# A change to a kernel

A Trainium2 kernel in raw Bass. Each change is traced through the code before it is run; then its result is given, and at the end why.

## The inputs

From the reference program:

~~~python
kernel_name = 'mk_decoder_postln_d1_seqx_r2_d645f7'
~~~

The reference program's inputs, by name, type and shape:

~~~text
x: float32 [32, 100, 512]
ctx_1024: float32 [32, 722, 512]
L0_attn_Wq: float32 [512, 512]
L0_attn_Wk: float32 [512, 512]
L0_attn_Wv: float32 [512, 512]
L0_attn_Wo: float32 [512, 512]
L0_attn_bo: float32 [512]
L0_attn_w: float32 [16]
L0_attn_v: float32 [16]
L0_xattn_Wq: float32 [512, 512]
L0_xattn_bq: float32 [512]
L0_xattn_Wk: float32 [512, 512]
L0_xattn_bk: float32 [512]
L0_xattn_Wv: float32 [512, 512]
L0_xattn_bv: float32 [512]
L0_xattn_Wo: float32 [512, 512]
L0_xattn_bo: float32 [512]
L0_ffn_w_gate: int32 [1536, 512]
L0_ffn_w_up: int32 [1536, 512]
L0_ffn_w_down: int32 [512, 1536]
~~~

## The kernel

This version passes the check below. Parts that the changes do not touch are left out, as marked.

~~~python
from contextlib import ExitStack
import concourse.bass as bass
from concourse import mybir
B, T, S, D, H = 32, 100, 722, 512, 16
HD = D // H
F = 1536
P = 128
KD = D // P
KF = F // P
N = B * T
GT = 640
NG = N // GT
TT = GT // P
HALF = GT // 2
HALF_P = P // 2
QUADS = H // 4
QT = 4 * T
EPS = 1e-5
FSCALE = 1.0 / 127.0
ISQ = float(HD) ** -0.5
# ... lines 21 to 26 stand in the diff
ALU = mybir.AluOpType
ACT = mybir.ActivationFunctionType
AX = mybir.AxisListType
def wait(eng, sem, value):
    if isinstance(value, int) and value <= 0:
        return
    eng.wait_ge(sem, value)
# ... lines 34 to 38 left out
def col(base, width):
    return slice(base, base + width) if isinstance(base, int) else bass.ds(base, width)
def products(pe, out, terms, chunks, lhs, rhs):
    last = None
    for k in range(chunks):
        for n, (a, b) in enumerate(terms):
            last = pe.matmul(out, lhs(a, k), rhs(b, k),
                             start=(k == 0 and n == 0), stop=(k == chunks - 1 and n == len(terms) - 1))
    return last
SPLIT = ((0, 0), (0, 1), (1, 0))
class Split:
    def __init__(self, sb, name, shape):
# ... lines 51 to 70 stand in the diff
        return 16 * ((n - present) // 2 + 1) if n >= present else 0
    def load(sp, which=every):
        for n in which:
# ... lines 74 to 96 stand in the diff
    next_w = raws[0:2]
    HALVES = 2 * KD
    UNITS = 2 * HALVES + TT
    TOTAL = NG * UNITS
# ... lines 101 to 103 left out
    HH = H // 2
# ... lines 105 to 107 left out
    with ExitStack() as ctx, ExitStack() as of_attention, ExitStack() as of_units, ExitStack() as of_outputs:
        def sb(name, shape, dt=F32):
            return of_attention.enter_context(nc.sbuf_tensor("A_" + name, shape, dt))
        def right(held, name, shape, dt=F32):
            return held.enter_context(nc.sbuf_tensor(name, shape, dt, side="right"))
        def unit_sb(name, shape, dt=F32):
            return right(of_units, "A_" + name, shape, dt)
        def out_sb(name, shape, dt=F32):
            return right(of_outputs, "C_" + name, shape, dt)
        def psum(name):
            return ctx.enter_context(nc.psum_tensor("A_" + name, [P, 512], F32))
        staging = [right(ctx, f"wstage{i}", [P, KD, D]) for i in range(2)]
        ident = cross_w("ident", [P, P], F32)
        minus_half = cross_w("minus_half", [P, 1], F32)
        W = [Split(unit_sb, n, [P, KD, D]) for n in ("wq", "wk", "wv")]
        wv_raw = unit_sb("wv_raw", [P, KD, D])
        xraw = unit_sb("xraw", [P, KD, GT])
        xs = [Split(unit_sb, f"x{i}", [P, KD, GT]) for i in range(2)]
# ... lines 126 to 131 left out
        qs = [sb(f"q{i}", [P, QUADS, T]) for i in range(2)]
        ks = [sb(f"k{i}", [P, QUADS, T]) for i in range(2)]
# ... lines 134 to 137 left out
        neg_max = sb("neg_max", [T, 2, H])
        rowsum, inv = sb("rowsum", [T, 2, HH]), sb("inv", [T, 2, HH])
        oo = [sb(f"o{i}", [P, QUADS, T]) for i in range(2)]
        ps_s = ctx.enter_context(nc.psum_tensor("A_ps_s", [P, 4, 512], F32))
# ... lines 142 to 149 left out
        next_loaded, consts = sem("A_next_loaded"), sem("A_consts")
# ... lines 151 to 156 left out
        s_done, rel_done, max_done, sub_done = (sem("A_" + n) for n in ("s_done", "rel_done", "max_done", "sub_done"))
        exp_done, sum_done, inv_done, norm_done = (sem("A_" + n) for n in ("exp_done", "sum_done", "inv_done", "norm_done"))
# ... lines 159 to 162 left out
        def block_of(r):
            h = 0 if r < HALVES else 1
            r -= 0 if h == 0 else HALVES + 2
# ... lines 166 to 168 left out
        def slot(s, i):
            first, last = units_before(s), units_before(s + 1)
            return range(min(first + i, last), min(first + i + 1, last) if i < 3 else last)
        assert units_before(LAST_UNITS) < units_before(LAST_UNITS + 1) == TOTAL
        for s in range(B):
            g, r = divmod(s * T + T - 1, GT)
            assert units_before(s) > UNITS * g + (HALVES - 1 if r < HALF else 2 * HALVES + 1)
            assert units_before(s + 1) > UNITS * g + V_UNIT[r // P]
        bo_b, bq_c = out_sb("bo_b", [P, D]), out_sb("bq_c", [P, KD])
        oraw, os = out_sb("oraw", [P, KD, GT]), Split(out_sb, "o", [P, KD, GT])
        xb = out_sb("xb", [P, TT, D])
        r = [out_sb(f"r{i}", [P, D]) for i in range(2)]
# ... lines 181 to 184 left out
        x1 = out_sb("x1", [P, TT, D])
        x1s = Split(out_sb, "x1s", [P, KD, GT])
        qo = out_sb("qo", [P, KD, GT])
        ints = [out_sb(f"ints{j}", [P, F], I32) for j in range(3)]
# ... lines 189 to 200 stand in the diff
        y_done, r_done, stat_done, mv_done, eps_done = (sem("C_" + n) for n in
                                                        ("y_done", "r_done", "stat_done", "mv_done", "eps_done"))
        rstd_done, x1_done, x1_stored = sem("C_rstd_done"), sem("C_x1_done"), sem("C_x1_stored")
        tx_done, th_done, tl_done = sem("C_t_done"), sem("C_th_done"), sem("C_tl_done")
        q_done, qf_done = sem("C_q_done"), sem("C_qf_done")
# ... lines 206 to 209 left out
        with nc.Block() as block:
            c_load, c_high, c_low = split_weights([r.rearrange("(k p) n -> p k n", p=P) for r in raws], norm_w + cross,
                                                  [t[:, :, :] for t in staging], w_loaded_c, w_high_c, w_low_c, present=2)
            @block.sync
            def _(sp):
                x_cols = xT.rearrange("(k p) t -> p k t", p=P)
                tiled = [d.rearrange("(m p) t -> p m t", p=P) for d in (q_d, k_d, o_d)]
                def load_x(g):
# ... lines 218 to 220 left out
                    sp.dma_start(xraw[:, :, :], x_cols[:, :, col(g * GT, GT)]).then_inc(x_loaded, 16)
                def store_unit(u):
                    g, r = divmod(u, UNITS)
                    if r in V_UNIT:
                        n = TT * g + V_UNIT.index(r)
                        sp.wait_ge(unit_out, u + 1)
                        sp.dma_start(v_d[col(n * P, P), :], v_out[n % V_RING][:, :]).then_inc(v_stored[n % V_RING], 16)
# ... lines 228 to 233 left out
                def load_qk(b):
                    g, r = divmod(b * T + T - 1, GT)
                    wait(sp, s_done, b - 1)
                    for which, dst in ((0, qs), (1, ks)):
                        sp.wait_ge(qk_stored[which][r // HALF], 16 * (g + 1))
                        sp.dma_start(dst[b % 2][:, :, :], tiled[which][:, :, col(b * T, T)]).then_inc(qk_loaded[b % 2], 16)
                def load_v(b):
                    n = (b * T + T - 1) // P
                    wait(sp, pv_done, QUADS * (b - 2))
                    sp.wait_ge(v_stored[n % V_RING], 16 * (n // V_RING + 1))
                    sp.dma_start(vs[b % 3][:, :], v_d[col(b * T, T), :]).then_inc(v_loaded[b % 3], 16)
                def store_o(b):
                    sp.wait_ge(o_done, b + 1)
                    sp.dma_start(tiled[2][:, :, col(b * T, T)], oo[b % 2][:, :, :]).then_inc(o_stored[b % 2], 16)
# ... lines 248 to 281 left out
                sp.dma_start(staging[1][:, :, :], wk.rearrange("(k p) n -> p k n", p=P)).then_inc(w_loaded[1], 16)
# ... lines 283 to 286 left out
                for n, raw in enumerate(next_w):
                    sp.wait_ge(w_low, KD * (n + 1))
                    if n > 0:
                        sp.dma_start(staging[n][:, :, :], raw.rearrange("(k p) n -> p k n", p=P)).then_inc(next_loaded, 16)
                        continue
                    for m in range(4):
                        sp.dma_start(staging[n][HD * m:HD * (m + 1), :, :],
                                     raw[col(m * P, P), :].rearrange("(j d) n -> d j n", j=4)).then_inc(next_loaded, 16)
                stored = 0
                for s in range(B + 2):
# ... lines 297 to 307 left out
                    if s == LAST_UNITS + 1:
# ... lines 309 to 317 left out
                        sp.dma_start(bo_b[:, :], bo.rearrange("(a n) -> a n", a=1).broadcast_to([P, D]))\
                          .then_inc(b_loaded, 16)
                        sp.dma_start(bq_c[:, :], bq).then_inc(b_loaded, 16)
# ... lines 321 to 343 left out
            def _(pool):
# ... lines 345 to 357 left out
                def subtract_max(b, half):
                    pool.wait_ge(max_done, b + 1)
                    part = s_rel[b % 2][:, HH * half:HH * (half + 1), :]
                    pool.tensor_tensor(part, part, neg_max[:, b % 2, HH * half:HH * (half + 1)].unsqueeze(2)
                                       .broadcast_to([T, HH, T]), ALU.add).then_inc(sub_done, 1)
                def normalise(b, half):
                    pool.wait_ge(inv_done, 2 * b + half + 1)
                    part = e[b % 2][:, HH * half:HH * (half + 1), :]
# ... lines 366 to 381 left out
                pool.wait_ge(rhat_step, 2 * QUADS + 1)
# ... lines 383 to 393 left out
                pool.wait_ge(b_loaded, 32)
# ... lines 395 to 406 left out
            def _(act):
                def high_w(n, k):
                    if n == 0:
                        act.wait_ge(wq_loaded[k], 16)
                        tile = slice(k * P, (k + 1) * P)
                        act.activation(W[0][0][:, :, tile], staging[0][:, :, tile], ACT.Copy).then_inc(w_high, 1)
                        return
                    raw = (staging[1], wv_raw)[n - 1]
                    act.wait_ge(w_loaded[n], 16)
                    act.activation(W[n][0][:, k, :], raw[:, k, :], ACT.Copy).then_inc(w_high, 1)
                def table_exp(m):
                    if m == 0:
                        act.wait_ge(rows_loaded, 32)
                        act.activation(ev[:, :], vb[:, :], ACT.Exp).then_inc(arg_exp, 1)
                    act.wait_ge(arg_done, 2 + 4 * (m + 1))
                    heads = rhat[:, 4 * m:4 * m + 4, :]
                    act.activation(heads, heads, ACT.Exp).then_inc(arg_exp, 1)
                def take_unit(u):
                    g, r = divmod(u, UNITS)
                    act.wait_ge(unit_done, u + 1)
                    if r in V_UNIT:
                        n = TT * g + V_UNIT.index(r)
                        wait(act, v_stored[n % V_RING], 16 * (n // V_RING))
                        act.activation(v_out[n % V_RING][:, :], ps_a[u % 2][:, 0:D], ACT.Copy).then_inc(unit_out, 1)
# ... lines 431 to 434 left out
                    act.activation(qk_out[which][h][:, m, :], ps_a[u % 2][:, 0:HALF], ACT.Copy).then_inc(unit_out, 1)
                def exps(b, half):
                    act.wait_ge(sub_done, 2 * b + half + 1)
                    wait(act, t_done, QUADS * (b - 1))
                    part = slice(HH * half, HH * (half + 1))
                    act.activation(e[b % 2][:, part, :], s_rel[b % 2][:, part, :], ACT.Exp).then_inc(exp_done, 1)
                def take_transposed(b, bank):
                    quad = QUADS * b + bank
                    act.wait_ge(t_done, quad + 1)
                    wait(act, pv_done, quad - 1)
                    act.activation(pT[bank % 2][:, :, :], ps_t[0:T, 0:QT].rearrange("p (m t) -> p m t", m=4),
                                   ACT.Copy).then_inc(pT_done, 1)
                def take_result(b):
                    act.wait_ge(pv_done, QUADS * (b + 1))
                    wait(act, o_stored[b % 2], 16 * (b // 2))
                    act.activation(oo[b % 2][:, :, :], ps_o[:, 0:QT].rearrange("p (m t) -> p m t", m=QUADS),
                                   ACT.Copy).then_inc(o_done, 1)
                def high_o(g, i):
                    cols = slice(i * P, (i + 1) * P)
                    act.wait_ge(o_loaded, 16 * (g + 1))
                    wait(act, y_done, TT * (g - 1) + i + 1)
                    act.activation(os[0][:, :, cols], oraw[:, :, cols], ACT.Copy).then_inc(o_high, 1)
                def high_x1(g, i):
                    n = TT * g + i
                    act.wait_ge(tx_done, n + 1)
                    wait(act, q_done, QU * g)
                    act.activation(x1s[0][:, :, i * P:(i + 1) * P],
                                   ps_tx[n % 2].rearrange("p (k c) -> p k c", k=KD), ACT.Copy).then_inc(th_done, 1)
                act.wait_ge(first_loaded[0], 16)
                for k in range(KD):
                    act.activation(xs[0][0][:, k, 0:HALF], xraw[:, k, 0:HALF], ACT.Copy).then_inc(first_high, 1)
# ... lines 466 to 499 left out
                for g in range(NG):
# ... lines 501 to 503 left out
                        for i in range(TT):
                            high_o(g + 2, i)
                    if g == 0:
# ... lines 507 to 513 stand in the diff
                    for k in range(KD):
                        dve.wait_ge(w_high, KD * n + k + 1)
                        if n == 0:
                            dve.wait_ge(wq_loaded[k], 16)
                            tile = slice(k * P, (k + 1) * P)
                            dve.tensor_tensor(W[0][1][:, :, tile], staging[0][:, :, tile],
                                              W[0][0][:, :, tile].bitcast(F32), ALU.subtract).then_inc(w_low, 1)
                            continue
                        raw = (staging[1], wv_raw)[n - 1]
                        dve.wait_ge(w_loaded[n], 16)
                        dve.tensor_tensor(W[n][1][:, k, :], raw[:, k, :], W[n][0][:, k, :].bitcast(F32),
                                          ALU.subtract).then_inc(w_low, 1)
                def table_arguments(m):
                    if m == 0:
                        dve.wait_ge(rows_loaded, 32)
                        dve.wait_ge(consts, 1)
# ... lines 530 to 536 left out
                def table_rest(m):
                    heads, done = rhat[:, 4 * m:4 * m + 4, :], 2 * m
# ... lines 539 to 544 left out
                    dve.wait_ge(rhat_step, done + 2)
                    for i in range(4):
                        h = 4 * i + m
                        last = dve.tensor_scalar(rhat[:, 4 * m + i, :], rhat[:, 4 * m + i, :], ev[:, h:h + 1], None, ALU.mult)
                    last.then_inc(rhat_step, 1)
                def scale_max(b):
                    dve.wait_ge(s_done, b + 1)
                    wait(dve, exp_done, 2 * (b - 1))
# ... lines 553 to 557 left out
                    dve.tensor_reduce(neg_max[:, b % 2, :], s_rel[b % 2][:, :, :], AX.X, ALU.max, negate=True)\
                       .then_inc(max_done, 1)
                def invert_sums(b, half):
                    n = 2 * b + half
                    dve.wait_ge(exp_done, n + 1)
# ... lines 563 to 566 left out
                    dve.reciprocal(inv[:, half, :], rowsum[:, half, :]).then_inc(inv_done, 1)
                def low_o(g, i):
                    cols = slice(i * P, (i + 1) * P)
                    dve.wait_ge(o_high, TT * g + i + 1)
                    dve.wait_ge(o_loaded, 16 * (g + 1))
                    dve.tensor_tensor(os[1][:, :, cols], oraw[:, :, cols], os[0][:, :, cols].bitcast(F32),
                                      ALU.subtract).then_inc(o_low, 1)
                def normalise(n):
# ... lines 575 to 577 left out
                    dve.tensor_scalar(x1[:, n % TT, :], r[n % 2][:, :], mv[n % 2][:, 0:1], rstd[n % 2][:, 0:1],
                                      ALU.subtract, ALU.mult).then_inc(x1_done, 1)
# ... lines 580 to 615 left out
                def scale_q(g):
                    for u in range(QU):
                        n = QU * g + u
                        dve.wait_ge(q_done, n + 1)
# ... lines 620 to 628 left out
                for k in range(KD):
                    dve.wait_ge(first_high, k + 1)
                    dve.tensor_tensor(xs[0][1][:, k, 0:HALF], xraw[:, k, 0:HALF], xs[0][0][:, k, 0:HALF].bitcast(F32),
                                      ALU.subtract).then_inc(first_low, 1)
                low_w(0)
                low_w(1)
                for m in range(QUADS):
                    table_arguments(m)
                low_w(2)
                for m in range(QUADS):
# ... lines 639 to 654 left out
                dve.wait_ge(b_loaded, 32)
                for g in range(NG):
                    for i in range(TT):
                        low_x1(g, i)
                        if g + 1 < NG:
                            norm_tile(g + 1, i)
# ... lines 661 to 667 stand in the diff
                    g, r = divmod(u, UNITS)
                    x, out = xs[g % 2], ps_a[u % 2]
                    wait(pe, unit_out, u - 1)
                    if g == 0:
# ... lines 672 to 676 left out
                    if r in V_UNIT:
                        i = V_UNIT.index(r)
                        pe.wait_ge(w_low, 3 * KD)
                        products(pe, out[:, 0:D], SPLIT, KD,
                                 lambda a, k: x[a][:, k, i * P:(i + 1) * P],
                                 lambda a, k: W[2][a][:, k, :]).then_inc(unit_done, 1)
# ... lines 683 to 685 left out
                    products(pe, out[:, 0:HALF], SPLIT, KD,
                             lambda a, k: W[which][a][:, k, m * P:(m + 1) * P],
                             lambda a, k: x[a][:, k, h * HALF:(h + 1) * HALF]).then_inc(unit_done, 1)
                def scores(b):
                    pe.wait_ge(qk_loaded[b % 2], 32 * (b // 2 + 1))
                    wait(pe, rel_done, b)
                    for m in range(QUADS):
                        for j in range(4):
                            r = slice(HD * j, HD * (j + 1))
                            last = pe.matmul(ps_s[0:T, j, m * T:(m + 1) * T], qs[b % 2][r, m, :], ks[b % 2][r, m, :],
                                             start=True, stop=True, tile_position=(HD * j, 0))
                    last.then_inc(s_done, 1)
                def transposes(b, bank):
                    pe.wait_ge(norm_done, 2 * b + bank // 2 + 1)
                    wait(pe, pT_done, QUADS * b + bank)
                    for m in range(4):
                        last = pe.transpose(ps_t[0:T, m * T:(m + 1) * T], e[b % 2][:, 4 * bank + m, :], ident[0:T, 0:T])
                    last.then_inc(t_done, 1)
                def weighted_sum(b, bank):
# ... lines 705 to 707 left out
                    pe.wait_ge(pT_done, QUADS * b + bank + 1)
                    for m in range(4):
                        c = (4 * m + bank) * HD
                        last = pe.matmul(ps_o[HD * m:HD * (m + 1), bank * T:(bank + 1) * T], vs[b % 3][:, c:c + HD],
                                         pT[bank % 2][:, m, :], start=True, stop=True, tile_position=(0, HD * m))
                    last.then_inc(pv_done, 1)
# ... lines 714 to 720 left out
                def transpose_x1(g, i):
# ... lines 722 to 724 left out
                    for k in range(KD):
                        last = pe.transpose(ps_tx[n % 2][:, k * P:(k + 1) * P], x1[:, i, k * P:(k + 1) * P],
                                            ident[:, :])
                    last.then_inc(tx_done, 1)
                def project_q(g):
                    pe.wait_ge(tl_done, TT * (g + 1))
                    for u in range(QU):
                        n, m, h = QU * g + u, u // 2, u % 2
                        wait(pe, qf_done, n - 3)
                        products(pe, ps_q[u % 4][:, 0:HALF], SPLIT, KD,
                                 lambda a, k: norm_w[1][a][:, k, m * P:(m + 1) * P],
                                 lambda b, k: x1s[b][:, k, h * HALF:(h + 1) * HALF]).then_inc(q_done, 1)
                def between(s, i):
                    if s == B + 1 and i > 1:
                        if i == 2:
                            pe.wait_ge(w_low_c, KD)
# ... lines 741 to 747 left out
                pe.wait_ge(consts, 3)
                for s in range(B + 2):
                    b = s - 2
                    for i in range(4):
# ... lines 752 to 759 left out
                        if i == 2:
                            if s < B:
                                scores(s)
# ... lines 763 to 769 left out
                pe.wait_ge(pT_done, QUADS * B)
                pe.wait_ge(o_done, B)
                for g in range(NG):
# ... lines 773 to 776 left out
                    if g == 0:
                        pe.wait_ge(w_low_c, 2 * KD)
                    project_q(g)
    return cross
# ... lines 781 to 796 stand in the diff
        def sb(name, shape, dt=F32):
            return ctx.enter_context(nc.sbuf_tensor("D_" + name, shape, dt))
        def psum(name):
# ... lines 800 to 816 stand in the diff
        first_loaded = [sem(f"D_first_loaded{k}") for k in range(KD)]
        c_high, c_low = sem("D_c_high"), sem("D_c_low")
# ... lines 819 to 831 stand in the diff
            return moved[quad % QUADS]
        unit_at, sum_at, piece_at, queries_at = {}, {}, {}, {}
        for b in range(B):
            for u in range(KU):
                unit_at.setdefault(PAIRS * (b - 1) + u + 2, []).append(("k", b, u))
            for i in range(ST):
# ... lines 838 to 845 stand in the diff
        for s in unit_at:
            unit_at[s].sort()
        every_step = range(FIRST, STEPS + SUM_AFTER)
        turn, unit_count, before = {}, {}, []
        for s in every_step:
            for item in ([("o", sum_at[s], 0)] if s in sum_at else []) + unit_at.get(s, []):
                turn[item] = len(before)
                before.append(item)
                if item[0] != "o":
                    unit_count[item] = len(unit_count) + 1
        def bank(*item):
            return ps_p[turn[item] % 2]
        def wait_bank(pe, *item):
# ... lines 859 to 861 left out
            if kind == "k":
                pe.wait_ge(k_done, KU * b + n + 1)
# ... lines 864 to 867 left out
        with nc.Block() as block:
            spare = vs[1][:, :, :].rearrange("p a n -> p (a n)")
            first_raw = [craw[0][:, :], craw[1][:, :], spare[:, 0:S], spare[:, S:2 * S]]
            assert 2 * S <= (ST - 1) * D
            @block.sync
# ... lines 873 to 887 stand in the diff
                def move(quad):
                    sp.wait_ge(turn_done, 4 * quad + 4)
                    wait(sp, pv_done, quad - 1)
                    for d in range(1, BLOCKS):
                        for a in (0, 2, 1, 3):
                            j = (a + d) % BLOCKS
                            sp.dma_start(pT[quad % 2][32 * j:32 * (j + 1), a, :, :],
# ... lines 895 to 904 stand in the diff
                    load_ctx(1, k)
                for b in range(B):
                    if b + 1 < B:
                        load_q(b + 1)
                    if b > 0:
                        move(QUADS * b - 1)
# ... lines 911 to 913 left out
                    move(QUADS * b)
                    if b > 0:
                        store(b - 1)
                    move(QUADS * b + 1)
# ... lines 918 to 920 left out
                    move(QUADS * b + 2)
                move(QUADS * B - 1)
# ... lines 923 to 926 left out
            def _(pool):
                def normalise_first(s):
                    pool.wait_ge(inv_done, 2 * s + 1)
# ... lines 930 to 939 stand in the diff
                        wait(pool, u_done, max((unit_count[i] for i in unit_count if i[1] == b - 2), default=0))
                    wait_apart(pool, c_loaded[k % 2], 32 * (b - 1) + 16 * (k // 2) + 16, passed)
                    pool.tensor_copy(cs[b % 2][0][:, k, :], craw[k % 2][:, :]).then_inc(c_high, 1)
                    pool.wait_ge(c_high, KD * b + k + 1)
                    pool.tensor_tensor(cs[b % 2][1][:, k, :], craw[k % 2][:, :],
                                       cs[b % 2][0][:, k, :].bitcast(F32), ALU.subtract).then_inc(c_low, 1)
                for i in range(2):
# ... lines 947 to 968 stand in the diff
                    if i == 0:
# ... lines 970 to 979 stand in the diff
                    head = e[s % 2][:, 1, 0:S]
                    act.activation(head, head, ACT.Copy, scale=inv[:, 2 * (s % 2) + 1:2 * (s % 2) + 2])\
                       .then_inc(norm_done[1], 1)
                def move_diagonal(s):
                    quad = s // 2 - 1
                    act.wait_ge(turn_done, 4 * quad + 4)
                    wait(act, pv_done, quad - 1)
                    for a in ((0, 2), (1, 3))[s % 2]:
                        rows = slice(32 * a, 32 * (a + 1))
                        act.dma_start(pT[quad % 2][rows, a, :, :], turned[quad % 2][rows, a, :, :])\
                           .then_inc(moved_sem(quad), 16)
# ... lines 991 to 998 stand in the diff
                        continue
                    if s >= 0:
                        exps(2 * s)
                        exps(2 * s + 1)
                    for kind, b, n in unit_at.get(s, []):
# ... lines 1004 to 1007 left out
                    for kind, b, n in unit_at.get(s, []):
                        if kind == "v":
                            take_values(b, n)
                    if s > 1:
                        move_diagonal(s)
# ... lines 1013 to 1021 stand in the diff
                    wait(dve, norm_done[n % 2], n // 2 - 1)
                    dve.reciprocal(inv[:, n % 4:n % 4 + 1], rowsum[:, n % 4:n % 4 + 1]).then_inc(inv_done, 1)
                def turn_blocks(s, h):
                    quad = s // 2
                    dve.wait_ge(norm_done[h], s + 1)
                    if quad > 1:
                        dve.wait_ge(moved_sem(quad - 2), moved_count(quad - 2))
                    dve.transpose(turned[quad % 2][:, :, 2 * (s % 2) + h, :].rearrange("p j (t r) -> p t j r", r=32),
                                  e[s % 2][:, h, :].rearrange("p (t j r) -> p t j r", j=BLOCKS, r=32))\
                       .then_inc(turn_done, 1)
                def take_result(quad):
                    b, m = quad // QUADS, quad % QUADS
                    dve.wait_ge(pv_done, quad + 1)
                    if m == 0:
# ... lines 1036 to 1048 stand in the diff
                        maximum(2 * s + 1)
                    if s in sum_at:
                        take_result(sum_at[s])
                    for h in range(2):
                        if 0 < s <= STEPS:
                            turn_blocks(s - 1, h)
                        if s < STEPS:
                            inverse(2 * s + h)
# ... lines 1057 to 1091 stand in the diff
                    if m == 0:
                        pe.wait_ge(v_done, ST * (b + 1))
                    wait_bank(pe, "o", quad, 0)
                    out = bank("o", quad, 0)
                    for i in range(ST):
                        for j in range(4):
                            c = m * P + j * HD
                            last = pe.matmul(out[HD * j:HD * (j + 1), 0:T], vs[b % 2][:, i, c:c + HD],
# ... lines 1100 to 1109 stand in the diff
                        if kind == "k":
                            keys_unit(b, n)
                        else:
                            values_unit(b, n)
def phase_feed_forward(nc, sem, passed, o_d, x1_d, wo, bo, w_gate, w_up, w_down, biggest, out):
    PIECES = 3 * KD
    SLOTS = 4
    with ExitStack() as ctx:
        def sb(name, shape, dt=F32):
            return ctx.enter_context(nc.sbuf_tensor("E_" + name, shape, dt))
        def psum(name):
            return ctx.enter_context(nc.psum_tensor("E_" + name, [P, 512], F32))
        with nc.sbuf_tensor("E_w_f32", [P, PIECES, F], F32) as w_f32:
            pass
        w_f32r = sb("w_f32r", [P, PIECES, F], F32R)
        with nc.sbuf_tensor("E_below", [P, 2 * KF * GT - SLOTS * F], F32):
            with nc.sbuf_tensor("E_w_int", [P, SLOTS, F], I32) as w_int:
                pass
        hs = Split(sb, "hidden", [P, KF, GT])
        wos = Split(sb, "wo", [P, KD, D])
        acts = Split(sb, "acts", [P, KD, GT])
        oraw = sb("oraw", [P, KD, GT])
        x2 = sb("x2", [P, TT, D])
        x1b = [sb(f"x1b{i}", [P, D]) for i in range(2)]
        bo_b = sb("bo_b", [P, D])
        gated = [sb(f"gated{i}", [P, HALF]) for i in range(2)]
        r = {n: sb("r_" + n, [P, D]) for n in "ab"}
# ... lines 1137 to 1151 left out
        b_loaded, consts = sem("E_b_loaded"), sem("E_consts")
# ... lines 1153 to 1182 left out
        with nc.Block() as block:
            @block.sync
            def _(sp):
                o_rows = o_d.rearrange("(k p) t -> p k t", p=P)
                def load_o(g):
                    if later(g):
                        sp.wait_ge(o_low, KD * g)
                    sp.dma_start(oraw[:, :, :], o_rows[:, :, col(g * GT, GT)]).then_inc(o_loaded, 16)
# ... lines 1191 to 1205 left out
                sp.dma_start(bo_b[:, :], bo.rearrange("(a n) -> a n", a=1).broadcast_to([P, D])).then_inc(b_loaded, 16)
# ... lines 1207 to 1232 left out
            def _(pool):
                pool.memset(minus_half[:, :], -0.5).then_inc(consts, 1)
                pool.memset(ident[:, :], 0.0).then_inc(consts, 1)
                pool.wait_ge(consts, 2)
# ... lines 1237 to 1247 left out
                def low_h(g):
                    for u in range(HU):
# ... lines 1250 to 1252 left out
                        cols = slice(h * HALF, (h + 1) * HALF)
# ... lines 1254 to 1410 left out
            def _(pe):
# ... lines 1412 to 1418 left out
                def transpose_x2(g, i):
# ... lines 1420 to 1422 left out
                    for k in range(KD):
                        last = pe.transpose(ps_t[i % 2][:, k * P:(k + 1) * P], x2[:, i, k * P:(k + 1) * P],
                                            ident[:, :])
                    last.then_inc(t_done, 1)
                def feed_forward(w, view):
                    both = ((0, 0), (0, 1))
                    def gate_and_up(g):
                        for u in range(HU):
# ... lines 1431 to 1436 left out
                            for ps, first in ((ps_g, 0), (ps_u, KD)):
                                last = products(pe, ps[u % 2][:, 0:HALF], both, KD,
# ... lines 1439 to 1478 left out
def build_decoder(nc, x, xT, ctxT, a_wq, a_wk, a_wv, a_wo, a_bo, a_w, a_v,
                  x_wq, x_bq, x_wk, x_bk, x_wv, x_bv, x_wo, x_bo, w_gate, w_up, w_down, out):
    with ExitStack() as ctx:
        def sem(name):
            return ctx.enter_context(nc.semaphore(name))
# ... lines 1484 to 1488 left out
        cq_d, co_d = dram("cross_q", [D, N]), dram("cross_o", [D, N])
        biggest = ctx.enter_context(nc.sbuf_tensor("biggest", [P, 3], F32))
        with ExitStack() as outer:
            def cross_w(name, shape, dt):
                return outer.enter_context(nc.sbuf_tensor(name, shape, dt))
# ... lines 1494 to 1527 left out
~~~

## The check

Each version is built for the chip and then run in the instruction-level simulator with its race detector on. The run must end, and the outputs must be finite and agree with the reference within bounds. A version can fail by a data race, a semaphore race, a deadlock, NaN or inf, wrong values, a read of memory that it has not written, or a refusal by the build. The simulator fills memory that was never written with NaN and refuses most reads of bytes that still belong to an earlier tile.

## Change 1, to the kernel above

~~~diff
--- before.py
+++ after.py
@@ -21,6 +21,7 @@
 EXACT = 4096.0
 MASK = 2.0 ** 100
 FLOOR = 2.0 ** -90
+FAR = -3.0e38
 F32 = mybir.dt.float32
 F32R = mybir.dt.float32r
 I32 = mybir.dt.int32
@@ -51,20 +52,6 @@
         self.parts = [sb(name + "_high", shape, F32R), sb(name + "_low", shape, F32R)]
     def __getitem__(self, part):
         return self.parts[part]
-class WrappedSplit:
-    def __init__(self, sb, name):
-        self.parts = [sb(name + "_high", [P, KD, KD, P + HALF_P], F32R),
-                      sb(name + "_low", [P, KD, KD, P + HALF_P], F32R)]
-    def __getitem__(self, part):
-        return self.parts[part]
-def wrap_high(act, target, sem_high, done, sem_wrapped):
-    act.wait_ge(sem_high, done)
-    for k in range(KD):
-        act.activation(target[0][:, k, :, P:], target[0][:, k, :, 0:HALF_P].bitcast(F32), ACT.Copy).then_inc(sem_wrapped, 1)
-def wrap_low(dve, target, sem_low, done, sem_wrapped):
-    dve.wait_ge(sem_low, done)
-    for k in range(KD):
-        dve.tensor_copy(target[1][:, k, :, P:], target[1][:, k, :, 0:HALF_P].bitcast(F32)).then_inc(sem_wrapped, 1)
 def split_weights(raws, targets, staging, sem_loaded, sem_high, sem_low, present=0):
     every = range(len(raws))
     def loaded(n):
@@ -74,23 +61,18 @@
             wait(sp, sem_high, KD * (n - 1))
             wait(sp, sem_low, KD * (n - 1))
             sp.dma_start(staging[n % 2], raws[n]).then_inc(sem_loaded[n % 2], 16)
-    def chunk(tile, k):
-        return tile[:, k, :] if len(tile.shape) == 3 else tile[:, k, :, 0:P]
-    def raw(n, k):
-        rows = staging[n % 2][:, k, :]
-        return rows if len(targets[n][0].shape) == 3 else rows.rearrange("p (m c) -> p m c", c=P)
     def high(act, which=every, chunks=range(KD)):
         for n in which:
             for k in chunks:
                 wait(act, sem_loaded[n % 2], loaded(n))
-                act.activation(chunk(targets[n][0], k), raw(n, k), ACT.Copy).then_inc(sem_high, 1)
+                act.activation(targets[n][0][:, k, :], staging[n % 2][:, k, :], ACT.Copy).then_inc(sem_high, 1)
     def low(dve, which=every, chunks=range(KD)):
         for n in which:
             for k in chunks:
                 wait(dve, sem_high, KD * n + k + 1)
                 wait(dve, sem_loaded[n % 2], loaded(n))
-                dve.tensor_tensor(chunk(targets[n][1], k), raw(n, k),
-                                  chunk(targets[n][0], k).bitcast(F32), ALU.subtract).then_inc(sem_low, 1)
+                dve.tensor_tensor(targets[n][1][:, k, :], staging[n % 2][:, k, :],
+                                  targets[n][0][:, k, :].bitcast(F32), ALU.subtract).then_inc(sem_low, 1)
     return load, high, low
 def phase_self_attention(nc, sem, passed, xT, wq, wk, wv, w, v, q_d, k_d, v_d, o_d, x, bo, bq, x1_d, cq_d, raws, cross_w,
                          w_gate, w_up, w_down, biggest):
@@ -189,12 +171,12 @@
         piece_max = out_sb("piece_max", [P, 3])
         norm_w = [Split(lambda n, shape, dt: right(of_outputs, n, shape, dt), n, [P, KD, D]) for n in ("self_wo", "cross_wq")]
         of_attention.close()
-        cross = [WrappedSplit(cross_w, "cross_wk"), Split(cross_w, "cross_wv", [P, KD, D])]
+        cross = [Split(cross_w, n, [P, KD, D]) for n in ("cross_wk", "cross_wv")]
         ps_y, ps_tx = ps_a, [ps_s[:, 0, :], ps_s[:, 1, :]]
         ps_q = [ps_s[:, 2, :], ps_s[:, 3, :], ps_t[:, :], ps_o[:, :]]
         b_loaded = sem("C_b_loaded")
         w_loaded_c = [sem("C_w_loaded0"), sem("C_w_loaded1")]
-        w_high_c, w_low_c, w_wrapped = sem("C_w_high"), sem("C_w_low"), sem("C_w_wrapped")
+        w_high_c, w_low_c = sem("C_w_high"), sem("C_w_low")
         o_loaded = sem("C_o_loaded")
         o_high, o_low = sem("C_o_high"), sem("C_o_low")
         xb_loaded, xb_done = sem("C_x_loaded"), sem("C_xb_done")
@@ -507,7 +489,6 @@
                         act.wait_ge(b_freed, 1)
                         act.wait_ge(pv_done, QUADS * B)
                         c_high(act, [2, 3])
-                        wrap_high(act, cross[0], w_high_c, 3 * KD, w_wrapped)
             @block.vector
             def _(dve):
                 def low_w(n):
@@ -661,7 +642,6 @@
                     scale_q(g)
                     if g == 0:
                         c_low(dve, [2, 3])
-                        wrap_low(dve, cross[0], w_low_c, 3 * KD, w_wrapped)
             @block.tensor
             def _(pe):
                 def unit(u):
@@ -781,16 +761,19 @@
 def phase_cross_attention(nc, sem, passed, ctxT, cq_d, W, bk, bv, o_d):
     ST = -(-S // P)
     LAST = S - (ST - 1) * P
-    SH = S // 2
-    KN = SH + 1
+    PARTS = 3
+    PART = -(-S // PARTS)
+    BANK_HALF = 256
+    HALVES = ((0, 362), (362, S))
     PAIRS = H // 2
     KU = 2 * QUADS
     BLOCKS = P // 32
     QB = T // BLOCKS
     RUN = ST * 32
     STEPS = PAIRS * B
-    SUM_AFTER = 5
-    V_STEP = (4, 6, 7, 8, 10, 11)
+    SUM_AFTER = 6
+    V_STEP = (5, 6, 7, 9, 10, 11)
+    QUERY_STEP = (2, 4, 6, 7)
     PIECE_STEP = (4, 5, 7, 8)
     FIRST = -6
     with ExitStack() as ctx:
@@ -800,17 +783,18 @@
             return ctx.enter_context(nc.psum_tensor("D_" + name, [P, 512], F32))
         craw = [sb(f"craw{i}", [P, S]) for i in range(2)]
         cs = [Split(sb, f"ctx{i}", [P, KD, S]) for i in range(2)]
-        ks = sb("keys", [P, QUADS, 2, KN])
+        ks = sb("keys", [P, QUADS, S])
         vs = [sb(f"values{i}", [P, ST, D]) for i in range(2)]
-        qraw = sb("qraw", [P, PAIRS, T])
-        qs = sb("queries", [P, PAIRS, BLOCKS, 32])
+        qraw = sb("qraw", [P, QUADS, T])
+        qs = sb("queries", [P, QUADS, BLOCKS, 32])
         e = [sb(f"e{i}", [P, 2, ST * P]) for i in range(2)]
         turned = [sb(f"turned{i}", [P, BLOCKS, 4, RUN]) for i in range(2)]
         pT = [sb(f"pT{i}", [P, BLOCKS, 4, RUN]) for i in range(2)]
         oo = [sb(f"o{i}", [P, QUADS, T]) for i in range(2)]
-        bk_c, bv_c = [sb(f"bk_c{i}", [P, KD]) for i in range(2)], sb("bv_c", [P, KD])
+        bk_c, bv_c = sb("bk_c", [P, KD]), sb("bv_c", [P, KD])
         neg_max, rowsum, inv = (sb(n, [P, 4]) for n in ("neg_max", "rowsum", "inv"))
-        ps_s = [ctx.enter_context(nc.psum_tensor(f"D_ps_s{i}", [P, 1024], F32)) for i in range(3)]
+        ps_s = ctx.enter_context(nc.psum_tensor("D_ps_s", [P, 4 * PARTS * BANK_HALF], F32))
+        of_head = ps_s[:, :].rearrange("p (h a c) -> p h a c", h=4, a=PARTS)
         ps_p = [psum(f"ps_p{i}") for i in range(2)]
         b_loaded, consts = sem("D_b_loaded"), sem("D_consts")
         c_loaded = [sem("D_c_loaded0"), sem("D_c_loaded1")]
@@ -819,13 +803,14 @@
         q_loaded, q_done = sem("D_q_loaded"), sem("D_q_done")
         u_done, k_done, v_done = sem("D_u_done"), sem("D_k_done"), sem("D_v_done")
         s_done, max_done, exp_done = sem("D_s_done"), sem("D_max_done"), sem("D_exp_done")
+        left_bank = sem("D_left_bank")
         inv_done, turn_done = sem("D_inv_done"), sem("D_turn_done")
         norm_done = [sem("D_norm_done0"), sem("D_norm_done1")]
         moved = [sem(f"D_moved{m}") for m in range(QUADS)]
         pv_done, o_done = sem("D_pv_done"), sem("D_o_done")
         stored = [sem("D_stored0"), sem("D_stored1")]
-        def both_banks(n):
-            return ps_s[n % 3][:, :].rearrange("p (a c) -> p a c", a=2)[:, :, 0:SH]
+        def parts_of(n):
+            return of_head[:, n % 4, :, 0:PART]
         def moved_count(quad):
             return 16 * BLOCKS * BLOCKS * (quad // QUADS + 1)
         def moved_sem(quad):
@@ -838,8 +823,7 @@
                 unit_at.setdefault(PAIRS * (b - 1) + V_STEP[i], []).append(("v", b, i))
             for m in range(QUADS):
                 sum_at[PAIRS * b + 2 * m + SUM_AFTER] = QUADS * b + m
-            for i in range(PAIRS):
-                queries_at.setdefault(PAIRS * (b - 1) + min(i + 2, PAIRS - 1), []).append((b, i))
+                queries_at[PAIRS * (b - 1) + QUERY_STEP[m]] = (b, m)
             for k in range(KD):
                 if b > 0:
                     piece_at.setdefault(PAIRS * (b - 2) + PIECE_STEP[k], []).append((b, k))
@@ -873,15 +857,13 @@
             def _(sp):
                 c_rows = ctxT.rearrange("b (k p) t -> b p k t", p=P)
                 o_rows = o_d.rearrange("(m p) t -> p m t", p=P)
-                q_rows = cq_d.rearrange("(g r) t -> r g t", r=HALF_P)
+                q_rows = cq_d.rearrange("(m p) t -> p m t", p=P)
                 def load_ctx(b, k):
                     wait(sp, c_low, KD * b + k - 1)
                     sp.dma_start(craw[k % 2][:, :], c_rows[b, :, k, :]).then_inc(c_loaded[k % 2], 16)
                 def load_q(b):
-                    wait(sp, q_done, PAIRS * b)
-                    for c in range(2):
-                        sp.dma_start(qraw[HALF_P * c:HALF_P * (c + 1), :, :], q_rows[:, :, col(b * T, T)])\
-                          .then_inc(q_loaded, 16)
+                    wait(sp, q_done, QUADS * b)
+                    sp.dma_start(qraw[:, :, :], q_rows[:, :, col(b * T, T)]).then_inc(q_loaded, 16)
                 def store(b):
                     sp.wait_ge(o_done, QUADS * (b + 1))
                     sp.dma_start(o_rows[:, :, col(b * T, T)], oo[b % 2][:, :, :]).then_inc(stored[b % 2], 16)
@@ -895,10 +877,7 @@
                                          turned[quad % 2][32 * a:32 * (a + 1), j, :, :]).then_inc(moved_sem(quad), 16)
                 for k in range(KD):
                     sp.dma_start(first_raw[k], c_rows[0, :, k, :]).then_inc(first_loaded[k], 16)
-                sp.dma_start(bk_c[0][:, :], bk).then_inc(b_loaded, 16)
-                for c in range(2):
-                    sp.dma_start(bk_c[1][HALF_P * c:HALF_P * (c + 1), :], bk[HALF_P * (1 - c):HALF_P * (2 - c), :])\
-                      .then_inc(b_loaded, 16)
+                sp.dma_start(bk_c[:, :], bk).then_inc(b_loaded, 16)
                 sp.dma_start(bv_c[:, :], bv).then_inc(b_loaded, 16)
                 load_q(0)
                 for k in range(KD):
@@ -930,10 +909,10 @@
                     head = e[s % 2][:, 0, 0:S]
                     pool.tensor_scalar(head, head, inv[:, 2 * (s % 2):2 * (s % 2) + 1], None, ALU.mult)\
                         .then_inc(norm_done[0], 1)
-                def block_queries(b, i):
-                    pool.wait_ge(q_loaded, 32 * (b + 1))
-                    wait(pool, s_done, PAIRS * (b - 1) + i + 1)
-                    pool.tensor_copy(qs[:, i, :, 0:QB], qraw[:, i, :].rearrange("p (a q) -> p a q", a=BLOCKS))\
+                def block_queries(b, m):
+                    pool.wait_ge(q_loaded, 16 * (b + 1))
+                    wait(pool, s_done, QUADS * (b - 1) + m + 1)
+                    pool.tensor_copy(qs[:, m, :, 0:QB], qraw[:, m, :].rearrange("p (a q) -> p a q", a=BLOCKS))\
                         .then_inc(q_done, 1)
                 def split_piece(b, k):
                     if k == 0:
@@ -947,22 +926,23 @@
                     pool.memset(e[i][:, :, S:ST * P], 0.0).then_inc(consts, 1)
                     pool.memset(vs[i][:, ST - 1, :], 0.0).then_inc(consts, 1)
                 pool.memset(qs[:, :, :, :], 0.0).then_inc(consts, 1)
-                pool.wait_ge(consts, 5)
+                pool.wait_ge(consts, 6)
                 pool.wait_ge(c_low, KD)
                 for s in range(-PAIRS, STEPS):
                     if s >= 0:
                         normalise_first(s)
-                    for b, i in queries_at.get(s, []):
-                        block_queries(b, i)
+                    if s in queries_at:
+                        block_queries(*queries_at[s])
                     for b, k in piece_at.get(s, []):
                         split_piece(b, k)
             @block.scalar
             def _(act):
                 def take_keys(b, u):
+                    m, (first, end) = u // 2, HALVES[u % 2]
                     act.wait_ge(u_done, unit_count["k", b, u])
-                    wait(act, s_done, PAIRS * (b - 1) + u // 2 * 2 + 2)
-                    act.activation(ks[:, u // 2, u % 2, :], bank("k", b, u)[:, 0:KN], ACT.Identity,
-                                   bias=bk_c[u % 2][:, u // 2:u // 2 + 1]).then_inc(k_done, 1)
+                    wait(act, s_done, QUADS * (b - 1) + m + 1)
+                    act.activation(ks[:, m, first:end], bank("k", b, u)[:, 0:end - first], ACT.Identity,
+                                   bias=bk_c[:, m:m + 1]).then_inc(k_done, 1)
                 def take_values(b, i):
                     rows = P if i < ST - 1 else LAST
                     act.wait_ge(u_done, unit_count["v", b, i])
@@ -970,10 +950,10 @@
                         wait(act, pv_done, QUADS * (b - 1))
                     act.activation(vs[b % 2][0:rows, i, :], bank("v", b, i)[0:rows, 0:D], ACT.Copy).then_inc(v_done, 1)
                 def exps(n):
-                    act.wait_ge(max_done, n + 1)
+                    act.wait_ge(max_done, 2 * (n // 2) + 2)
                     wait(act, turn_done, 2 * (n // 2) - 2)
-                    act.activation(e[n // 2 % 2][:, n % 2, 0:S].rearrange("p (a b) -> p a b", a=2), both_banks(n),
-                                   ACT.Exp, bias=neg_max[:, n % 4:n % 4 + 1],
+                    act.activation(e[n // 2 % 2][:, n % 2, 0:PARTS * PART].rearrange("p (a c) -> p a c", a=PARTS),
+                                   parts_of(n), ACT.Exp, bias=neg_max[:, n % 4:n % 4 + 1],
                                    accum_out=rowsum[:, n % 4:n % 4 + 1]).then_inc(exp_done, 1)
                 def normalise_second(s):
                     act.wait_ge(inv_done, 2 * s + 2)
@@ -991,8 +971,8 @@
                 for k in range(KD):
                     act.wait_ge(first_loaded[k], 16)
                     act.activation(cs[0][0][:, k, :], first_raw[k], ACT.Copy).then_inc(c_high, 1)
-                act.wait_ge(consts, 5)
-                act.wait_ge(b_loaded, 64)
+                act.wait_ge(consts, 6)
+                act.wait_ge(b_loaded, 32)
                 for s in range(FIRST, STEPS + 2):
                     if s >= STEPS:
                         move_diagonal(s)
@@ -1013,9 +993,9 @@
             @block.vector
             def _(dve):
                 def maximum(n):
-                    dve.wait_ge(s_done, n // 2 + 1)
+                    dve.wait_ge(s_done, n // 4 + 1)
                     wait(dve, exp_done, n - 3)
-                    dve.tensor_reduce(neg_max[:, n % 4:n % 4 + 1], both_banks(n), AX.XY, ALU.max, negate=True)\
+                    dve.tensor_reduce(neg_max[:, n % 4:n % 4 + 1], parts_of(n), AX.XY, ALU.max, negate=True)\
                        .then_inc(max_done, 1)
                 def inverse(n):
                     dve.wait_ge(exp_done, n + 1)
@@ -1036,13 +1016,14 @@
                         wait(dve, stored[b % 2], 16 * (b // 2))
                     dve.tensor_scalar(oo[b % 2][:, m, :], bank("o", quad, 0)[:, 0:T], bv_c[:, m:m + 1], None, ALU.add)\
                        .then_inc(o_done, 1)
+                dve.memset(of_head[:, :, PARTS - 1, PART - 1:PART], FAR).then_inc(consts, 1)
                 for k in range(KD):
                     dve.wait_ge(c_high, k + 1)
                     dve.wait_ge(first_loaded[k], 16)
                     dve.tensor_tensor(cs[0][1][:, k, :], first_raw[k], cs[0][0][:, k, :].bitcast(F32),
                                       ALU.subtract).then_inc(c_low, 1)
-                dve.wait_ge(b_loaded, 64)
-                dve.wait_ge(consts, 5)
+                dve.wait_ge(b_loaded, 32)
+                dve.wait_ge(consts, 6)
                 for s in range(STEPS + SUM_AFTER):
                     if s < STEPS:
                         maximum(2 * s)
@@ -1057,35 +1038,40 @@
             @block.tensor
             def _(pe):
                 def keys_unit(b, u):
-                    m, half = u // 2, u % 2
-                    cols = slice(half * HALF_P, half * HALF_P + P)
-                    keys = slice(0, KN) if half == 0 else slice(S - KN, S)
+                    m, (first, end) = u // 2, HALVES[u % 2]
                     if u == 0:
                         pe.wait_ge(c_low, KD * (b + 1))
                     wait_bank(pe, "k", b, u)
-                    products(pe, bank("k", b, u)[:, 0:KN], SPLIT, KD,
-                             lambda a, k: W[0][a][:, k, m, cols],
-                             lambda a, k: cs[b % 2][a][:, k, keys]).then_inc(u_done, 1)
+                    products(pe, bank("k", b, u)[:, 0:end - first], SPLIT, KD,
+                             lambda a, k: W[0][a][:, k, m * P:(m + 1) * P],
+                             lambda a, k: cs[b % 2][a][:, k, first:end]).then_inc(u_done, 1)
                 def values_unit(b, i):
                     rows = P if i < ST - 1 else LAST
                     wait_bank(pe, "v", b, i)
                     products(pe, bank("v", b, i)[0:rows, 0:D], SPLIT, KD,
                              lambda a, k: cs[b % 2][a][:, k, i * P:i * P + rows],
                              lambda a, k: W[1][a][:, k, :]).then_inc(u_done, 1)
-                def scores(s):
-                    b, i = s // PAIRS, s % PAIRS
-                    m = i // 2
-                    pe.wait_ge(q_done, s + 1)
+                def scores(quad):
+                    b, m = quad // QUADS, quad % QUADS
+                    pe.wait_ge(q_done, quad + 1)
                     pe.wait_ge(k_done, KU * b + 2 * m + 2)
-                    wait(pe, exp_done, 2 * s - 1)
-                    for half in range(2):
-                        for j in range(2):
-                            r = HD * (2 * ((i + half) % 2) + j)
-                            last = pe.matmul(ps_s[(2 * s + j) % 3][:, 512 * half:512 * half + SH],
-                                             qs[r:r + HD, i, :, :].rearrange("p a q -> p (a q)"),
-                                             ks[r:r + HD, m, half, half:half + SH],
-                                             start=True, stop=True, tile_position=(r, 0))
-                    last.then_inc(s_done, 1)
+                    wait(pe, exp_done, 4 * quad)
+                    def part(j, a):
+                        first, end = a * PART, min(a * PART + PART, S)
+                        rows = slice(HD * j, HD * (j + 1))
+                        return pe.matmul(of_head[:, j, a, 0:end - first],
+                                         qs[rows, m, :, :].rearrange("p a q -> p (a q)"), ks[rows, m, first:end],
+                                         start=True, stop=True, tile_position=(HD * j, 0))
+                    part(0, 0)
+                    part(1, 0).then_inc(left_bank, 1)
+                    part(2, 0)
+                    part(3, 0).then_inc(left_bank, 1)
+                    for j in range(4):
+                        part(j, 1)
+                    pe.wait_ge(left_bank, 2 * (quad + 1))
+                    for j in range(3):
+                        part(j, 2)
+                    part(3, 2).then_inc(s_done, 1)
                 def weighted_sum(quad):
                     b, m = quad // QUADS, quad % QUADS
                     pe.wait_ge(moved_sem(quad), moved_count(quad))
@@ -1100,10 +1086,10 @@
                                              pT[quad % 2][:, :, j, 32 * i:32 * i + QB],
                                              start=(i == 0), stop=(i == ST - 1), tile_position=(0, HD * j))
                     last.then_inc(pv_done, 1)
-                pe.wait_ge(consts, 5)
+                pe.wait_ge(consts, 6)
                 for s in every_step:
-                    if 0 <= s < STEPS:
-                        scores(s)
+                    if 0 <= s < STEPS and s % 2 == 0:
+                        scores(s // 2)
                     if s in sum_at:
                         weighted_sum(sum_at[s])
                     for kind, b, n in unit_at.get(s, []):
~~~

### Trace

1. The hunks, in order.
- `FAR = -3.0e38` is added.
- `WrappedSplit`, `wrap_high` and `wrap_low` go, and `split_weights` addresses 3-D tiles directly.
- `cross[0]` becomes a plain `Split` of [P, 4, 512]; `w_wrapped` and its two calls go.
- Cross attention constants: `PARTS`, `PART`, `BANK_HALF`, `HALVES`, `SUM_AFTER` 6, `V_STEP`, `QUERY_STEP`.
- Tiles: `ks`, `qraw`, `qs`, `bk_c` are reshaped; one `ps_s` of 3072 floats replaces three of 1024; `left_bank` is new.
- `queries_at` holds one query per key; `load_q` is one DMA; `b_loaded` totals 32.
- Pool, ACT, DVE: `consts` is 6, `take_keys`, `exps` and `maximum` change, and a DVE memset of PSUM is added.
- PE: `keys_unit` uses halves, and `scores` takes a quad of four heads.

2. Weights. Is anything left that waits for the wrap? The printed users of `w_wrapped` were the two removed calls. `keys_unit` now reads `W[0][a][:, k, m * P:(m + 1) * P]`, all 512 columns of which `c_high`/`c_low` write. Each cross_wk part shrinks from 12288 to 8192 bytes per partition, so the cross tiles occupy less of the freed attention area, still after `act.wait_ge(pv_done, QUADS * B)`. `ks` goes from 2896 to 2888 floats, `qraw` halves, so space falls.

3. PSUM layout. Head h, part a starts at float (3h+a)*256. Six banks plus two `ps_p` banks make eight. Head 0 holds bank 0 and the first half of bank 1; head 1 the second half of bank 1 and bank 2; head 2 bank 3 and half of 4; head 3 half of 4 and bank 5. `PART` is 241, and the last part of a head has 722-482 = 240 columns. No output crosses a bank.

4. Do two row tiles write one bank at once? The Trainium skill's PSUM page makes that a collision that software must exclude. Shared banks are 1, with (1,0) and (0,2), and 4, with (3,0) and (2,2). `part(1, 0)` and `part(3, 0)` each increment `left_bank`; `pe.wait_ge(left_bank, 2 * (quad + 1))` stands before every `part(j, 2)`. For quad 0 the value is 2, for quad 127 it is 256, both reachable only when each increment has arrived. Parts (j,0) and (j,1) use banks 0,1,3,4 and 0,2,3,5; the repeated banks 0 and 3 have the same row tile. Part (1,2) shares bank 2 only with (1,1), and (3,2) bank 5 only with (3,1). The suspicion closes.

5. Does one increment on `part(3, 2)` cover the quad? The Trainium skill's TensorE page says matmuls start and complete in program order, so the last completion covers the eleven earlier parts.

6. Do ACT and DVE meet in a bank? Heads 0 and 1 share bank 1. `exps` now waits `max_done >= 2 * (n // 2) + 2`: for n=0 both maxima of the pair. The next maxima, n=2 and 3, use banks 3 to 5 while ACT reads 0 to 2. Maximum 4 needs `s_done` 2, and `scores(1)` waits `exp_done >= 4`. PE therefore rewrites a bank only after all four exps, each of which followed its maxima. That orders all three engines.

7. The 723rd column. `parts_of(n)` reads 3*241 columns, and column 240 of part 2 is not written by any matmul. Who writes it? The DVE memset on `of_head[:, :, 2, 240:241]`, fp32 into PSUM, legal for DVE, on all 128 partitions. PE, ACT and DVE wait `consts` 6 before using it. Could `start=True` in the same bank destroy it? The PSUM page says first_mm clears bits, not data, and unwritten bytes keep their values, readable by VectorE and ScalarE. Thus FAR lasts across quads. Exp of -3e38 plus a finite bias is 0; it adds 0 to `rowsum` and writes 0 to `e` column 722, inside the 768 columns and already zero. Scores of padded query rows are 0, giving finite sums of 722.

8. `consts`: Pool gives four memsets plus `qs`, 5; DVE gives 1. Every wait is for the total 6, so the arrival order is immaterial. The DVE memset precedes any DVE wait, so no cycle arises.

9. Heads and operands. Quad m, rows 32j hold head 4m+j in both `qs` (from `(m p) t`) and `ks`. Maximum and exp use n = 4*quad+j, with e slot n//2 % 2 and half n % 2, matching `turn_blocks` and value columns `m * P + j * HD`. Key units are 362 and 360 columns, adjacent, covering 0 to 722, each below 512.

10. Query loop. Batch 0 copies run at Pool steps -6, -4, -2, -1. `load_q(1)` waits `q_done` 4, and Pool waits `q_loaded` 32 for batch 1. At Pool step 2, query (1,0) waits `s_done` 1, issued at PE step 0. At step 7, (1,3) waits 4, issued at PE step 6. Last batch behaves alike; keys are distinct, so no dictionary entry is lost.

11. Keys. `take_keys(b, 2m)` sits at ACT step 8(b-1)+2m+2 and waits for scores (b-1,m) at PE step 8(b-1)+2m. Scores (b,m) come at 8b+2m, after `k_done` from ACT step 8(b-1)+2m+3. Neither a stale read nor a cycle.

12. `SUM_AFTER` 6. Sum of quad q is at PE step 2q+6. `move_diagonal` at ACT steps 2q+2 and 2q+3 waits `pv_done >= q-1`, reached at PE step 2q+2. PE there first waits for exps of ACT step 2q+1, already earlier in ACT's order. `take_values(b, 0)` at step 8(b-1)+5 waits `pv_done` 4(b-1), produced at PE step 8(b-1)+4. Would the old step 4 matter? The new 5 keeps it strictly later.

13. Sync queue. `store(b-1)` waits `o_done` 4b, DVE step 8b+4; the following `move(4b+1)` needs turns of the same step 8b+4, and its consumer is PE step 8b+8. The last sum is at `STEPS`+4, inside `STEPS + SUM_AFTER`; ACT ends at `STEPS`+1, the last diagonal. The load lines between moves are left out; batch pieces keep their steps 8b+4 to 8b+8, and batch b value units end at 8b+3, before `split_piece` reuses `cs`. No cycle follows from the printed lines.

14. Nothing followed to a failure. The riskiest new access is the shared bank 1 or 4 between row tiles, closed by `pe.wait_ge(left_bank, 2 * (quad + 1))`; next is the FAR column, closed by its memset and `consts` 6. The forecast is that the version passes, with remaining doubt on unprinted waits.

Verdict before the run: it passes the check (chance of passing: 84 in 100).

### Result

The version passed the check. It also gave the right result on a Trainium2 chip.

## Why change 1 passed

A near version failed with a semaphore race:

~~~text
SemaphoreRace: Pool (I-10273) waits for semaphore $183 D_consts >= 5, which can be met by Pool (I-10266) (incremented it to 1), Pool (I-10267) (incremented it to 2), DVE (I-16067) (incremented it to 3), Pool (I-10268) (incremented it to 4), Pool (I-10269) (incremented it to 5) and also by Pool (I-10266) (incremented it to 1), Pool (I-10267) (incremented it to 2), Pool (I-10268) (incremented it to 4), Pool (I-10269) (incremented it to 5), Pool (I-10270) (incremented it to 6): on hardware the wait may pass after either.
~~~

From that version to this one:

~~~diff
--- before.py
+++ after.py
@@ -804,4 +804,5 @@
         u_done, k_done, v_done = sem("D_u_done"), sem("D_k_done"), sem("D_v_done")
         s_done, max_done, exp_done = sem("D_s_done"), sem("D_max_done"), sem("D_exp_done")
+        left_bank = sem("D_left_bank")
         inv_done, turn_done = sem("D_inv_done"), sem("D_turn_done")
         norm_done = [sem("D_norm_done0"), sem("D_norm_done1")]
@@ -926,5 +927,5 @@
                     pool.memset(vs[i][:, ST - 1, :], 0.0).then_inc(consts, 1)
                 pool.memset(qs[:, :, :, :], 0.0).then_inc(consts, 1)
-                pool.wait_ge(consts, 5)
+                pool.wait_ge(consts, 6)
                 pool.wait_ge(c_low, KD)
                 for s in range(-PAIRS, STEPS):
@@ -1056,12 +1057,20 @@
                     pe.wait_ge(k_done, KU * b + 2 * m + 2)
                     wait(pe, exp_done, 4 * quad)
-                    for a in range(PARTS):
+                    def part(j, a):
                         first, end = a * PART, min(a * PART + PART, S)
-                        for j in range(4):
-                            rows = slice(HD * j, HD * (j + 1))
-                            last = pe.matmul(of_head[:, j, a, 0:end - first],
-                                             qs[rows, m, :, :].rearrange("p a q -> p (a q)"), ks[rows, m, first:end],
-                                             start=True, stop=True, tile_position=(HD * j, 0))
-                    last.then_inc(s_done, 1)
+                        rows = slice(HD * j, HD * (j + 1))
+                        return pe.matmul(of_head[:, j, a, 0:end - first],
+                                         qs[rows, m, :, :].rearrange("p a q -> p (a q)"), ks[rows, m, first:end],
+                                         start=True, stop=True, tile_position=(HD * j, 0))
+                    part(0, 0)
+                    part(1, 0).then_inc(left_bank, 1)
+                    part(2, 0)
+                    part(3, 0).then_inc(left_bank, 1)
+                    for j in range(4):
+                        part(j, 1)
+                    pe.wait_ge(left_bank, 2 * (quad + 1))
+                    for j in range(3):
+                        part(j, 2)
+                    part(3, 2).then_inc(s_done, 1)
                 def weighted_sum(quad):
                     b, m = quad // QUADS, quad % QUADS
~~~

The place that could most easily break is the count on `consts`. The change adds a sixth increment, `dve.memset(of_head[:, :, PARTS - 1, PART - 1:PART], FAR).then_inc(consts, 1)`, beside Pool's five. This version raises every printed wait to the total, Pool's included: `pool.wait_ge(consts, 6)`. A wait for all six can be met in one way only.

The near version kept `pool.wait_ge(consts, 5)`. Its message lists two sets that reach 5: four Pool increments plus DVE I-16067 with I-10270 absent, or Pool's five alone. The wait could therefore pass with one Pool memset unfinished. The rule behind the message is that an increment which a wait does not count, and which could stand in for one that it counts, must be ordered after the wait or after the increments that it counts; here it was ordered after neither.

The near version also lacks `left_bank`. There, parts (0,2) and (1,0) shared bank 1 from different row tiles with no wait between them. The Trainium skill's PSUM page says such writes can raise a collision and that software must keep them apart. Here `pe.wait_ge(left_bank, 2 * (quad + 1))` does so. The near run's message names only the semaphore, so that run shows no bank fault.

Column 240 of part 2 keeps FAR because first_mm clears bits, not data.

The trace in hindsight. The forecast was right. Step 8 decided it: five Pool increments and one DVE, every printed wait at 6. Step 4 closed the row-tile conflict on banks 1 and 4, with totals 2 for quad 0 and 256 for quad 127.

In step 4, "each increment" means those issued by then: two per quad, 2 at quad 0 and 256 at quad 127, since PE issues the later ones only after the wait.

Step 13's "batch b value units end at 8b+3" holds: `V_STEP` ends at 11, and 8(b-1)+11 = 8b+3. Steps 13 and 14 left unprinted waits open; the pass settles those for this check, and the chip run gave the right result.

To carry over. When a change adds an increment from another engine to a shared setup semaphore, recount the total and check that every wait asks for all of it, unless each increment it leaves out is ordered after the wait or after the increments it counts; when heads share a PSUM bank and quadrant, check that writes from different row tiles of one tiling mode are separated by a wait or an explicit drain.
